# A change to a kernel

A Trainium2 kernel in raw Bass. Each change is traced through the code before it is run; then its result is given, and at the end why.

## The inputs

The reference program's inputs, by name, type and shape:

~~~text
x: float32 [8, 96, 64, 64]
L0_conv_in_proj_w: float32 [384, 96]
L0_conv_conv_w: float32 [192, 1, 4]
L0_conv_conv_b: float32 [192]
L0_conv_x_proj_w: float32 [38, 192]
L0_conv_dt_proj_w: float32 [192, 6]
L0_conv_dt_proj_b: float32 [192]
L0_conv_A_log: float32 [192, 16]
L0_conv_D: float32 [192]
L0_conv_out_proj_w: float32 [96, 192]
L0_conv_ln_gamma: float32 [96]
L0_conv_ln_beta: float32 [96]
L1_attn_Wqkv: float32 [96, 288]
L1_attn_bqkv: float32 [288]
L1_attn_Wff: float32 [96, 96]
L1_attn_bff: float32 [96]
L1_ffn_W1: float32 [384, 96]
L1_ffn_b1: float32 [384]
L1_ffn_W2: float32 [96, 384]
L1_ffn_b2: float32 [96]
~~~

## The kernel

This version passes the check below. Parts that the changes do not touch are left out, as marked.

~~~python
import numpy as np
import concourse.bass as bass
from concourse import mybir
from contextlib import ExitStack
B, C, L = 8, 96, 4096
INNER, STATE, TAPS, RANK = 192, 16, 4, 6
HEADS, HIDDEN = 6, 384
T = 512
CH = L // T
HALO = TAPS - 1
S = T + 1
LOW = 128
HIGH = INNER - LOW
NSUB = 4
QUADS = 6
QUAD = 4
BLOCKS = QUADS * QUAD
LEAD = 2
ROW = C * L // 128
GT = ROW // CH
FIRST = 3
ZS = 3
XS = 3
LINEAR = 40.0
H = T // 2
W2 = T + H
SPIN = 256
AHEAD = 2
# ... lines 29 to 34 stand in the diff
NDA = 2
FEED_PE = [("apply", 0), ("up1", 4), ("down", 5), ("var", 2), ("up0", 3), ("up2", 3), ("cen", 1)]
FEED_ACT = [("hc1", 4), ("yc", 5), ("ln", 2), ("rs", 2), ("hc0", 3), ("sq", 1), ("hc2", 3)]
FEED_DVE = [("q8", 3), ("x2", 0), ("hb0", 4), ("hb2", 4), ("hb1", 4), ("h8", 4), ("yb", 5)]
OVER = 1
def build(nc, I, cols, out):
    f32, f16 = mybir.dt.float32, mybir.dt.float16
    fp8 = mybir.dt.float8e5
    ALU = mybir.AluOpType
# ... lines 44 to 46 left out
    with ctx:
# ... lines 48 to 51 left out
        def sem(name):
            return ctx.enter_context(nc.semaphore(name))
        LAST = B * CH - 1
# ... lines 55 to 65 left out
        def place(k):
            return (k if known(k) else k.c) % CH
        def there(k):
            return not known(k) or 0 <= k <= LAST
        def early(k):
            return not known(k) or 0 <= k <= LAST - CH
        def leading(k):
            return 0 < k < CH + 1
        def inside(k):
# ... lines 75 to 80 stand in the diff
            return k * per + more if known(k) else k.first[per] + (k.c * per + more)
        def kept(k):
            return count(k, 16, 16 * (CH + 2) + 16)
        class Progress:
            def __init__(self, name, per=1, exists=there):
                self.sem, self.per, self.exists = sem(name), per, exists
            def at(self, k, n=None):
                return count(k, self.per, LEAD * self.per + (self.per if n is None else n))
        class ByBatch(Progress):
            def at(self, k, n=None):
                return batch(k) * self.per + (LEAD * self.per + (self.per if n is None else n))
        class Ahead(Progress):
            def at(self, k):
                return count(k, 1, LEAD + 1 - FIRST * CH)
        R = sb("R", [128, QUADS, QUAD, S])
        flat = R[:, :, :, :].rearrange("p s q t -> p (s q t)")
        gx = [flat[:, n * ROW:(n + 1) * ROW].rearrange("p (k t) -> p k t", t=T) for n in range(FIRST)]
        stage = flat[:, FIRST * ROW:QUADS * QUAD * S]
# ... lines 99 to 113 left out
        wz, cb, dsk, wx, one_row, dtw = (W[n] for n in ("wz_in", "conv_b", "D", "wx", "one_row", "dtw"))
# ... lines 115 to 142 left out
        Bs = sb("Bs", [128, 2, 2, T])
# ... lines 144 to 147 left out
        us = sb("us", [128, QUADS, T])
        D = sb("D", [128, NDBU, QUAD, T + 1])[:, :, :, 0:T]
        bc_d = nc.dram_tensor("bc_d", (2, 2, STATE, T), f32).ap()
        lo_d = nc.dram_tensor("lo_d", (2, 2, 32, QUAD, T), f32).ap()
# ... lines 152 to 176 left out
        Y, PB, G0, G1, G2, G3 = bank("Y"), bank("PB"), bank("G0"), bank("G1"), bank("G2"), bank("G3")
# ... lines 178 to 180 left out
        gx_in = [sem("gx_in0"), sem("gx_in1"), sem("gx_in2"), sem("gx_in3")]
        g_stats = sem("g_stats")
        s_in = sem("s_in")
        passed = sem("passed")
        x_in, xq_in = sem("x_in"), sem("xq_in")
        bc_out, sp_out = sem("bc_out"), [sem("dl_out"), sem("du_out")]
        b_in = [sem("b_in0"), sem("b_in1")]
        c_in = [sem("c_in0"), sem("c_in1")]
# ... lines 189 to 194 stand in the diff
        x1_in, th_in = sem("x1_in"), sem("th_in")
        late_x, late_t = sem("late_x"), sem("late_t")
        normed = Progress("normed")
        gset = ByBatch("gset")
        gn_mean, gn_dev = Ahead("gn_mean"), Ahead("gn_dev")
        gn_aggr, gn_mm, gn_act = ByBatch("gn_aggr"), ByBatch("gn_mm", 2), ByBatch("gn_act", 6, later)
        front_mm = Progress("front_mm", 4)
        front_ev = Progress("front_ev", 4)
        silued = Progress("silued", 2)
        back_mm = Progress("back_mm", 3)
        st_done = Progress("st_done")
        sp_done = Progress("sp_done", 3)
        dl_done, du_done = Progress("dl_done"), Progress("du_done")
        exp_done = Progress("exp_done", BLOCKS)
        b_put = Progress("b_put", 3)
        dbu_d, dbu_p = Progress("dbu_d", 3), Progress("dbu_p", 3)
        scanned = Progress("scanned", BLOCKS)
        hc_done = Progress("hc_done", QUADS)
        summed = Progress("summed", QUADS)
        skipped = Progress("skipped")
        gated = Progress("gated", 2)
        post_mm = Progress("post_mm", 6)
        post_act = Progress("post_act", 5)
        post_ln = Progress("post_ln", 2)
        post_dve = Progress("post_dve", 4)
        fold_mm, fold_ev = ByBatch("fold_mm", 4), ByBatch("fold_ev", 4, early)
        f_apply, last_tokens = sem("f_apply"), sem("last_tokens")
        f_x2, f_cen, f_sq, f_var = (Progress(n, 1, inside) for n in ("f_x2", "f_cen", "f_sq", "f_var"))
        f_ln, f_rs, f_q8 = (Progress(n, 1, inside) for n in ("f_ln", "f_rs", "f_q8"))
        f_up, f_h16, f_hb, f_h8 = (
# ... lines 225 to 233 stand in the diff
            for s in sems:
                eng.sem_inc(s.sem, LEAD * s.per)
        block = ctx.enter_context(nc.Block())
        def own_wait(eng):
            eng.sem_inc(passed, 1)
        EXP_LN, SILU = "natural_log_exp_and_others", "silu_and_others"
        PERS = (1, 2, 3, 4, 5, 6, 16, BLOCKS, 32)
        def iterations(eng, iteration, begin=-AHEAD, end=LAST + 1 + ON):
            for g in range(begin, end):
                iteration(g)
        def freed(progress, k, n=None):
            if not progress.exists(k):
# ... lines 246 to 251 stand in the diff
            for s in range(len(ks) + max(lag for _, lag in order)):
                for name, lag in order:
                    if 0 <= s - lag < len(ks):
                        steps[name](ks[s - lag])
        LEFT = list(range(LAST + 1 - CH - OVER, LAST + 1))
        LATE_CEN, LATE_VAR, LATE_UP, LATE_APPLY, LATE_DOWN = (G0, G1), G2, (DA[0], DA[1], Y), PB, G3
        def x1_of(m):
            if known(m) and m == LAST:
                return x1[:, :]
            return xt[:, m % XS, :] if early(m) else tx[:, place(m), :]
        def tokens_of(m):
            if known(m) and m == LAST:
# ... lines 264 to 269 left out
        def low(buf, s):
            return buf[:, 0:QUAD, :]
        def high(buf):
            return buf[:, QUAD:QUADS, :].unsqueeze(1).to_broadcast([128, 2, 2, T])
        def shaped(quad, s):
            return quad if s in LOWS else quad.rearrange("p (w i) t -> p w i t", i=2)
        def of_states(buf, s):
            if s in LOWS:
                h, w = LOWS[s]
                return buf[:, h, w, :].unsqueeze(1).to_broadcast([128, QUAD, T])
            return buf[:, HIGHS[s], :, :].unsqueeze(2).to_broadcast([128, 2, 2, T])
# ... lines 281 to 283 left out
        def _(sp_eng):
# ... lines 285 to 307 left out
            def load_stats(k):
                sp_eng.wait_ge(gn_dev.sem, gn_dev.at(k - 1))
# ... lines 310 to 312 left out
            def keep_x1(k):
                if not known(k) or k < LAST:
                    sp_eng.wait_ge(post_dve.sem, post_dve.at(k, 2))
# ... lines 316 to 318 left out
            def keep_th(k):
                if not known(k) or k < LAST:
                    sp_eng.wait_ge(post_dve.sem, post_dve.at(k, 3))
# ... lines 322 to 324 left out
            def spill_bc(k):
                sp_eng.wait_ge(st_done.sem, st_done.at(k))
                if there(k - 2):
                    for n in range(2):
                        sp_eng.wait_ge(b_in[n], count(k - 2, 16, 16))
                        sp_eng.wait_ge(c_in[n], count(k - 2, 16, 16))
# ... lines 331 to 336 left out
            def spill(k, w):
                done, src, spread_in = ((dl_done, dl, d_in), (du_done, du, u_in))[w]
                p = place(k) % 2
                sp_eng.wait_ge(done.sem, done.at(k))
                if there(k - 2):
                    for n in range(2):
                        sp_eng.wait_ge(spread_in[n], count(k - 2, 16, 16))
                sp_eng.dma_start(lo_d[p, w].rearrange("e i t -> (e i) t"), src[:, part(0)]).then_inc(sp_out[w], 16)
                spill_high(p, w, src)
            def first_spills():
# ... lines 347 to 349 left out
                for w, done, src in ((0, dl_done, dl), (1, du_done, du)):
                    sp_eng.wait_ge(done.sem, done.at(0))
                    sp_eng.sem_inc(sp_out[w], 16)
                    spill_high(0, w, src)
            def copies(src, n):
                return src.rearrange("e i t -> e (i t)").unsqueeze(1).to_broadcast([32, NSUB, n * T])
            def spread(k, w, n, dst, landed):
# ... lines 357 to 359 left out
                else:
                    sp_eng.wait_ge(sp_out[w], count(k, 48, 48))
                if n == 0:
                    sp_eng.dma_start(dst[:, 0:QUAD, :], copies(lo_d[p, w], QUAD)).then_inc(landed[0], 16)
                else:
                    sp_eng.dma_start(dst[:, QUAD:QUADS, :], copies(hi_d[p, w], 2)).then_inc(landed[1], 16)
            def spread_delta(k, n):
                sp_eng.wait_ge(exp_done.sem, exp_done.at(k - 1, (4, 6)[n] * QUAD))
                spread(k, 0, n, ds, d_in)
            def spread_du(k, n):
                if n == 0:
                    sp_eng.wait_ge(dbu_d.sem, dbu_d.at(k - 1))
                sp_eng.wait_ge(dbu_p.sem, dbu_p.at(k - 1, 1 + 2 * n))
                spread(k, 1, n, us, u_in)
# ... lines 374 to 376 left out
            def load_b(k, n):
                sp_eng.wait_ge(bc_out, count(k, 16, 16))
                sp_eng.wait_ge(dbu_d.sem, dbu_d.at(k - 1, 2 + n))
                sp_eng.wait_ge(dbu_p.sem, dbu_p.at(k - 1, 2 + n))
                sp_eng.dma_start(Bs[:, n, :, :].rearrange("p w t -> p (w t)"),
                                 states(place(k) % 2, 0, n)).then_inc(b_in[n], 16)
            def load_c(k, n):
                sp_eng.wait_ge(bc_out, count(k, 16, 16))
# ... lines 385 to 400 left out
            def store(m):
                sp_eng.wait_ge(f_out.sem, f_out.at(m))
# ... lines 403 to 405 left out
            def load_late():
                sp_eng.wait_ge(summed.sem, summed.at(LAST))
                sp_eng.wait_ge(x1_out, kept(LAST - 1))
                sp_eng.wait_ge(th_out, kept(LAST - 1))
# ... lines 410 to 413 left out
            def iteration(g):
# ... lines 415 to 461 left out
                if known(g) and g == LAST + 1:
                    load_late()
            iterations(sp_eng, iteration)
            for m in LEFT[OVER:]:
                sp_eng.wait_ge(f_out.sem, f_out.at(m))
                t = place(m) * T
                sp_eng.dma_start(out[batch(m), :, t:t + T], x1_of(m)).then_inc(o_out, 16)
            sp_eng.wait_ge(o_out, kept(LAST))
        @block.gpsimd
        def _(pool):
            credit(nc.gpsimd, by_pool)
            def first_delta_u():
                pool.wait_ge(dl_low, 1)
                pool.wait_ge(silued.sem, silued.at(0, 1))
                nc.gpsimd.tensor_tensor(du[:, part(0)], dl[:, part(0)], u[:, 0, part(0)], ALU.mult).then_inc(du_low, 1)
                pool.wait_ge(dl_done.sem, dl_done.at(0))
                nc.gpsimd.tensor_tensor(du[:, part(1)], dl[:, part(1)], u[:, 0, part(1)], ALU.mult).then_inc(du_done.sem, 1)
            def delta_u(k):
# ... lines 480 to 482 left out
                    pool.wait_ge(low_out[1], 16)
                pool.wait_ge(dl_done.sem, dl_done.at(k))
                pool.wait_ge(silued.sem, silued.at(k, 1))
                if there(k - 1):
                    pool.wait_ge(sp_out[1], count(k - 1, 48, 48))
                nc.gpsimd.tensor_tensor(du[:, :], dl[:, :], u[:, place(k) % 2, :], ALU.mult)\
                    .then_inc(du_done.sem, 1)
            def inputs(k, s, done=dbu_p.sem):
# ... lines 491 to 496 stand in the diff
                pool.wait_ge(scanned.sem, scanned.at(k, QUAD * (s + 1)))
                pool.wait_ge(c_in[pair(s)], count(k, 16, 16))
                nc.gpsimd.tensor_tensor(shaped(R[:, s, :, 0:T], s), shaped(R[:, s, :, 1:S], s), of_states(Cs, s),
                                        ALU.mult).then_inc(hc_done.sem, 1)
            def iteration(g):
                if there(g - 1):
                    product(g - 1, 5)
                if there(g):
# ... lines 505 to 518 left out
            def late_result(m):
                pool.wait_ge(f_yb.sem, f_yb.at(m))
                pool.wait_ge(f_x2.sem, f_x2.at(m))
                nc.gpsimd.tensor_tensor(x1_of(m), y16[:, :], x1_of(m), ALU.add).then_inc(f_out.sem, 1)
# ... lines 523 to 525 left out
        def _(act):
            credit(nc.scalar, by_act)
# ... lines 528 to 534 left out
            def chunk_mean(k):
                act.wait_ge(s_in, count(k, 16, 16 - 16 * FIRST * CH))
                if place(k) == 0:
                    act.wait_ge(gn_aggr.sem, gn_aggr.at(k - CH))
                i, j = place(k) // 2, 3 * (place(k) % 2)
                nc.scalar.activation(xg[:, :], xg[:, :], ACT.Identity, scale=1.0 / GT,
                                     accum_out=bsa[:, i, j + 1:j + 2]).then_inc(gn_mean.sem, 1)
            def chunk_dev(k):
                act.wait_ge(gn_mean.sem, gn_mean.at(k))
                i, j = place(k) // 2, 3 * (place(k) % 2)
                nc.scalar.activation(xg[:, :], xg[:, :], ACT.Square, scale=-1.0 * GT, bias=bsa[:, i, j + 1:j + 2],
                                     accum_out=bsa[:, i, j + 2:j + 3]).then_inc(gn_dev.sem, 1)
            def group_square(k, src, n):
                if n == 1:
                    act.wait_ge(gn_mm.sem, gn_mm.at(k, 1))
                    nc.scalar.activation(gt[:, 0:1], src[:, 0:1], ACT.Square).then_inc(gn_act.sem, 1)
                else:
                    act.wait_ge(gn_act.sem, gn_act.at(k, 1))
                    nc.scalar.activation(gt[:, 1:2], gt[:, 0:1], ACT.Identity,
                                         bias=mv[:, batch(k) % FIRST, 1:2]).then_inc(gn_act.sem, 1)
                    nc.scalar.activation(gt[0:C, 2:3], src[0:C, 1:2], ACT.Identity,
                                         scale=-1.0).then_inc(gn_act.sem, 1)
            def group_scale(k, src, n):
                if n == 1:
                    act.wait_ge(gn_mm.sem, gn_mm.at(k, 2))
                    nc.scalar.activation(gt[0:C, 3:4], src[0:C, 0:1], ACT.Ln,
                                         bias=epsn[0:C, :]).then_inc(gn_act.sem, 1)
                elif n == 2:
                    act.wait_ge(gn_act.sem, gn_act.at(k, 4))
                    nc.scalar.activation(gsc[:, :], gt[0:C, 3:4], ACT.Exp, scale=-0.5).then_inc(gn_act.sem, 1)
                else:
                    act.wait_ge(gn_act.sem, gn_act.at(k, 5))
                    nc.scalar.activation(gsh[:, :], gt[0:C, 2:3], ACT.Identity,
                                         scale=gsc[:, :]).then_inc(gn_act.sem, 1)
            for n in range(1, 3):
                group_square(0, G0, n)
            for n in range(1, 4):
                group_scale(0, G1, n)
            def set_batch(k):
                act.wait_ge(gn_act.sem, gn_act.at(k))
                nc.scalar.copy(cgs[:, 0:1], gsc[:, :])
                nc.scalar.copy(cgs[:, 1:2], gsh[:, :]).then_inc(gset.sem, 1)
                act.wait_ge(gset.sem, gset.at(k))
            def norm(k):
                if place(k) == 0:
                    set_batch(k)
                act.wait_ge(x_in, count(k, 16, 16))
                lo = HALO if place(k) == 0 else 0
                if lo:
                    act.wait_ge(front_mm.sem, front_mm.at(k - 1))
                    nc.scalar.copy(un[:, 0:HALO], zero[0:C, 0:HALO])
                nc.scalar.activation(un[:, lo:], un[:, lo:], ACT.Identity, bias=cgs[:, 1:2],
                                     scale=cgs[:, 0:1]).then_inc(normed.sem, 1)
            def front_evac(k, n, src):
                evac(k, n, src, n + 1)
            def evac(k, n, src, after):
                act.wait_ge(front_mm.sem, front_mm.at(k, after))
                if n == 0:
                    act.wait_ge(silued.sem, silued.at(k - 1, 1 if k == 1 else None))
                if n in (0, 3):
                    v = n // 3
                    nc.scalar.activation(raw[:, 0, part(v)], src[:, 0:T - H * v], ACT.Identity,
                                         bias=cb[:, v:v + 1]).then_inc(front_ev.sem, 1)
                else:
                    v = n - 1
                    nc.scalar.copy(raw[:, 1, part(v)], src[:, 0:T - H * v]).then_inc(front_ev.sem, 1)
            def silu_u(k, after=None):
                act.wait_ge(front_ev.sem, front_ev.at(k, after))
                act.wait_ge(skipped.sem, skipped.at(k - 2))
                act.wait_ge(du_done.sem, du_done.at(k - 2))
                nc.scalar.activation(u[:, place(k) % 2, :], raw[:, 0, :], ACT.Silu).then_inc(silued.sem, 1)
            def silu(k):
                silu_u(k)
                if there(k - ZS):
                    act.wait_ge(gated.sem, gated.at(k - ZS))
                nc.scalar.activation(z[:, k % ZS, :], raw[:, 1, :], ACT.Silu).then_inc(silued.sem, 1)
                nc.scalar.preload_act_table_set(EXP_LN)
            def state_rows(k, src):
                act.wait_ge(back_mm.sem, back_mm.at(k, 1))
                act.wait_ge(back_mm.sem, back_mm.at(k - 1))
                if there(k - 1):
                    act.wait_ge(bc_out, count(k - 1, 16, 16))
                nc.scalar.activation(st[:, :], src[:, :], ACT.Identity, bias=one_row).then_inc(st_done.sem, 1)
            def parts(k, v, src):
                act.wait_ge(back_mm.sem, back_mm.at(k, 2 + v))
                act.wait_ge(du_done.sem, du_done.at(k - 1))
                if there(k - 1):
                    act.wait_ge(sp_out[0], count(k - 1, 48, 48))
                if k == 1:
                    act.wait_ge(low_out[0], 16)
                nc.scalar.activation(dl[:, part(v)], src[:, 0:T - H * v], ACT.Exp).then_inc(sp_done.sem, 1)
            def softplus(k):
                act.wait_ge(sp_done.sem, sp_done.at(k, 2))
                nc.scalar.activation(dl[:, :], dl[:, :], ACT.Ln, bias=1.0).then_inc(sp_done.sem, 1)
            def put_b(k, s):
                if k == 0 and s == 1:
                    return
                h, w = LOWS[s]
# ... lines 633 to 640 stand in the diff
                    act.wait_ge(d_in[0 if s in LOWS else 1], count(k, 16, 16))
                act.wait_ge(scanned.sem, scanned.at(k, j + 1 - NDA))
                i = q if s in LOWS else QUAD + q % 2
                nc.scalar.activation(DA[j % NDA][:, :], ds[:, i, :], ACT.Exp,
                                     scale=A[:, j:j + 1]).then_inc(exp_done.sem, 1)
            def square(k, n, src):
                act.wait_ge(post_mm.sem, post_mm.at(k, 1 + 2 * n))
                act.wait_ge(post_mm.sem, post_mm.at(k, 2) if n else post_mm.at(k - 1, 4))
                nc.scalar.activation(sq[:, :], src[0:C, :], ACT.Square).then_inc(post_act.sem, 1)
            def inv_ln(k, n, src):
                act.wait_ge(post_mm.sem, post_mm.at(k, 2 + 2 * n))
                act.wait_ge(post_dve.sem, post_dve.at(k, 1) if n else post_dve.at(k - 1, 3))
                nc.scalar.activation(rs[:, :], src[0:C, :], ACT.Ln, bias=epsn[0:C, :]).then_inc(post_ln.sem, 1)
            def inv_std(k, n):
                act.wait_ge(post_ln.sem, post_ln.at(k, n + 1))
                nc.scalar.activation(rs[:, :], rs[:, :], ACT.Exp, scale=-0.5).then_inc(post_act.sem, 1)
            def token_copy(k, src):
                act.wait_ge(post_mm.sem, post_mm.at(k, 5))
                act.wait_ge(post_mm.sem, post_mm.at(k - 1, 6))
                nc.scalar.copy(tT[:, :, 0:C], src[:, 0:4 * C].rearrange("p (a c) -> p a c", c=C))\
                    .then_inc(post_act.sem, 1)
# ... lines 662 to 665 left out
            def inv_ln_x2(m, src):
                act.wait_ge(f_var.sem, f_var.at(m))
                act.wait_ge(f_q8.sem, f_q8.at(m - 1))
# ... lines 669 to 672 left out
            def hidden(m, n, src):
                act.wait_ge(f_up.sem, f_up.at(m, n + 1))
                act.wait_ge(f_h8.sem, f_h8.at(m - 1))
                nc.scalar.copy(h16[:, n, :], src[:, :]).then_inc(f_h16.sem, 1)
# ... lines 677 to 684 left out
                nc.scalar.activation(h8[:, :, :], h16[:, :, :], ACT.Relu, saturate=False).then_inc(f_h8.sem, 1)
            def output(m, src):
                act.wait_ge(f_down.sem, f_down.at(m))
                act.wait_ge(f_out.sem, f_out.at(m - 1))
                nc.scalar.copy(y16[:, :], src[0:C, :]).then_inc(f_y16.sem, 1)
            def output_bias(m):
                act.wait_ge(f_y16.sem, f_y16.at(m))
                nc.scalar.activation(y16[:, :], y16[:, :], ACT.Identity, bias=b2q[:, :]).then_inc(f_yb.sem, 1)
# ... lines 693 to 708 stand in the diff
                    group_square(g + 3, PB, 1)
                    group_square(g + 3, PB, 2)
                decay(g, 1, 3)
# ... lines 712 to 719 stand in the diff
                    group_scale(g + 3, PB, 3)
                put_b(g, 3)
                decay(g, 2, 2)
                square(g - 1, 0, G1)
                decay(g, 2, 3)
                norm(g + 2)
                inv_ln(g - 1, 0, G3)
                inv_std(g - 1, 0)
# ... lines 728 to 736 left out
                front_evac(g + 2, 0, G3)
                decay(g, 4, 1)
                front_evac(g + 2, 1, G1)
# ... lines 740 to 742 left out
                front_evac(g + 2, 2, G3)
# ... lines 744 to 750 left out
            def iteration(g):
                if leading(g):
# ... lines 753 to 756 left out
                if there(g + 1) and g > 0:
                    front_evac(g + 1, 3, G1)
# ... lines 759 to 772 left out
                if place(g + 3) == 0 and later(g + 3):
                    group_square(g + 3, PB, 1)
                if there(g):
                    decay(g, 1, 2)
                if place(g + 3) == 0 and later(g + 3):
                    group_square(g + 3, PB, 2)
                if there(g):
                    decay(g, 1, 3)
                if inside(g - 11):
                    output(g - 11, G1)
# ... lines 783 to 791 left out
                if place(g + 3) == 0 and later(g + 3):
                    group_scale(g + 3, PB, 1)
                if there(g):
                    decay(g, 2, 2)
                if there(g - 1):
                    square(g - 1, 0, G1)
# ... lines 798 to 807 left out
                if place(g + 3) == 0 and later(g + 3):
                    group_scale(g + 3, PB, 2)
# ... lines 810 to 813 left out
                if place(g + 3) == 0 and later(g + 3):
                    group_scale(g + 3, PB, 3)
# ... lines 816 to 823 left out
                if there(g + 2):
                    front_evac(g + 2, 0, G3)
# ... lines 826 to 832 left out
                if there(g + 2):
                    front_evac(g + 2, 1, G1)
# ... lines 835 to 838 left out
                if there(g + 2):
                    front_evac(g + 2, 2, G3)
# ... lines 841 to 870 left out
            def ending():
                k, m = LAST, LEFT[0] - 1
# ... lines 873 to 875 left out
                output(m - 1, G1)
# ... lines 877 to 882 left out
                inv_ln(k, 1, G1)
# ... lines 884 to 894 left out
            def beginning():
                nc.scalar.copy(un[:, 0:HALO], zero[0:C, 0:HALO])
                act.wait_ge(x_in, 16)
                act.wait_ge(gn_act.sem, gn_act.at(0))
                nc.scalar.activation(un[:, HALO:], un[:, HALO:], ACT.Identity, bias=gsh[:, :],
                                     scale=gsc[:, :]).then_inc(normed.sem, 1)
                nc.scalar.preload_act_table_set(SILU)
                set_batch(0)
                for v, src in enumerate((G3, G1)):
                    act.wait_ge(front_mm.sem, front_mm.at(0, 1 + v))
                    last = nc.scalar.activation(u[:, 0, part(v)], src[:, 0:T - H * v], ACT.Silu, bias=cb[:, v:v + 1])
                    if v == 0:
                        last.then_inc(front_ev.sem, 2)
                    else:
                        last.then_inc(silued.sem, 1)
# ... lines 910 to 912 left out
                for v in range(2):
                    act.wait_ge(front_mm.sem, front_mm.at(0, 3 + v))
                    nc.scalar.copy(z[:, 0, part(v)], DA[v][:, 0:T - H * v]).then_inc(front_ev.sem, 1)
                norm(1)
                parts(0, 0, G3)
                act.wait_ge(sp_done.sem, sp_done.at(0, 1))
                nc.scalar.activation(dl[:, part(0)], dl[:, part(0)], ACT.Ln, bias=1.0).then_inc(soft_low, 1)
                parts(0, 1, G0)
                act.wait_ge(sp_done.sem, sp_done.at(0, 2))
                nc.scalar.activation(dl[:, part(1)], dl[:, part(1)], ACT.Ln, bias=1.0).then_inc(sp_done.sem, 1)
# ... lines 923 to 926 left out
                act.wait_ge(front_ev.sem, front_ev.at(0))
                nc.scalar.activation(z[:, 0, :], z[:, 0, :], ACT.Silu).then_inc(silued.sem, 1)
                evac(1, 3, G1, 4)
# ... lines 930 to 934 left out
            iterations(act, iteration, 0, LAST + 1)
# ... lines 936 to 941 left out
        def _(dve):
# ... lines 943 to 947 left out
            def stats(n, parts):
                per = ROW // T // len(parts)
                if n:
                    dve.wait_ge(gn_aggr.sem, gn_aggr.at(CH * n - CH))
# ... lines 952 to 957 left out
                nc.vector.bn_aggr(mv[:, n, :], bst[:, :, :]).then_inc(gn_aggr.sem, 1)
# ... lines 959 to 964 left out
            credit(nc.vector, by_dve)
# ... lines 966 to 968 left out
            for t in range(TAPS):
                step(nc.vector.tensor_tensor(wcv[:, t, :], wxm, cwb[:, t, :], ALU.mult))
# ... lines 971 to 973 left out
            for v in range(2):
                step(nc.vector.tensor_scalar(wd[:, v, :], wd[:, v, :], dsk[:, v:v + 1], None, ALU.mult))
            step(nc.vector.tensor_scalar(wom[:, :], wom[:, :], 1.0 / C, None, ALU.mult))
            for v in range(3):
                step(nc.vector.tensor_scalar(wo[:, v, :], wo[:, v, :], wom[:, v:v + 1], None, ALU.subtract))
            step(nc.vector.tensor_scalar(w1q[:, :], w1f, 1.0, None, ALU.mult, saturate=False))
            step(nc.vector.tensor_scalar(w2q[:, :, :], w2f, 1.0, None, ALU.mult, saturate=False))
            step(nc.vector.tensor_scalar(b1h[:, :], b1f, 1.0, None, ALU.mult, saturate=False))
            step(nc.vector.tensor_scalar(b2h[:, :], b2f, 1.0, None, ALU.mult, saturate=False))
# ... lines 983 to 986 left out
            wf = PB[0:C + 1, 0:2 * C].rearrange("p (v c) -> p v c", c=C)
# ... lines 988 to 990 left out
            def aggregate(k):
                if known(k) and k < FIRST * CH:
                    return
                dve.wait_ge(gn_dev.sem, gn_dev.at(k + CH - 1))
                dve.wait_ge(gn_act.sem, gn_act.at(k - CH))
                own_wait(nc.vector)
                nc.vector.bn_aggr(mv[:, batch(k) % FIRST, :], bsa[:, :, :]).then_inc(gn_aggr.sem, 1)
            def inputs(k, s):
                dve.wait_ge(scanned.sem, scanned.at(k, QUAD * (s + 1 - NDBU)))
                if k == 0 and s == 1:
                    return
                dve.wait_ge(b_put.sem, b_put.at(k, BY_DVE[s]))
                dve.wait_ge(u_in[0], count(k, 16, 16))
# ... lines 1004 to 1009 stand in the diff
                if q == 0:
                    if k == 0 and s == 1:
                        dve.wait_ge(first_quad, 1)
                    elif s in BY_DVE:
                        dve.wait_ge(dbu_d.sem, dbu_d.at(k, BY_DVE[s]))
# ... lines 1015 to 1020 stand in the diff
            def delta(k, *src):
                for v in range(2):
                    if v or k:
                        dve.wait_ge(sp_done.sem, sp_done.at(k))
                    else:
                        dve.wait_ge(soft_low, 1)
                    last = nc.vector.scalar_tensor_tensor(out=dl[:, part(v)], in0=dl[:, part(v)],
                                                          scalar=LINEAR, in1=src[v][:, 0:T - H * v], op0=ALU.min, op1=ALU.max)
                    if k == 0 and v == 0:
                        last.then_inc(dl_low, 1)
                last.then_inc(dl_done.sem, 1)
                if known(k) and k == 0:
                    stats(2, gx_in[3:4])
            def gate(k, v):
                dve.wait_ge(summed.sem, summed.at(k, 4 + 2 * v))
                dve.wait_ge(post_mm.sem, post_mm.at(k - 1, 1))
                nc.vector.tensor_tensor(yv[:, part(v)], Y[:, 0:T - H * v], z[:, k % ZS, part(v)], ALU.mult).then_inc(gated.sem, 1)
            def scale_out(k, o):
                dve.wait_ge(post_act.sem, post_act.at(k, 2))
                nc.vector.scalar_tensor_tensor(out=o[0:C, :], in0=o[0:C, :], scalar=gam, in1=rs[:, :],
                                               op0=ALU.mult, op1=ALU.mult).then_inc(post_dve.sem, 1)
            def add_x(k, o):
                dve.wait_ge(post_dve.sem, post_dve.at(k, 1))
                dve.wait_ge(xq_in, count(k, 16, 16))
                nc.vector.scalar_tensor_tensor(out=x1[:, :], in0=o[0:C, :], scalar=bet, in1=xq[:, :],
                                               op0=ALU.add, op1=ALU.add).then_inc(post_dve.sem, 1)
            def token_norm(k, o):
                dve.wait_ge(post_act.sem, post_act.at(k, 4))
# ... lines 1049 to 1051 left out
                nc.vector.tensor_tensor(th[0:C, :], o[0:C, :], rs[:, :], ALU.mult).then_inc(post_dve.sem, 1)
            def gram(k, o):
                dve.wait_ge(post_mm.sem, post_mm.at(k, 6))
                dve.wait_ge(post_dve.sem, post_dve.at(k - 1))
                if place(k) == 0:
                    nc.vector.tensor_copy(G[:, :], o[0:C + 1, 0:C + 1]).then_inc(post_dve.sem, 1)
                else:
                    nc.vector.tensor_tensor(G[:, :], o[0:C + 1, 0:C + 1], G[:, :], ALU.add)\
                        .then_inc(post_dve.sem, 1)
            def fold(k, n, o):
                dve.wait_ge(fold_mm.sem, fold_mm.at(k, n))
                both = o[0:C + 1, 0:2 * C].rearrange("p (v c) -> p v c", c=C)
                if n == 1:
                    nc.vector.tensor_copy(ga[:, :], o[0:C + 1, 0:C]).then_inc(fold_ev.sem, 1)
                elif n == 2:
                    nc.vector.tensor_tensor(gk[:, :], o[0:C, 0:C], mask, ALU.mult).then_inc(fold_ev.sem, 1)
                elif n == 3:
                    nc.vector.tensor_copy(gp[0:C, :, :], both[0:C]).then_inc(fold_ev.sem, 1)
                else:
                    if there(k - CH - 1):
                        dve.wait_ge(f_x2.sem, f_x2.at(k - CH - 1))
                    nc.vector.tensor_copy(MT[:, batch(k) % 2, :, :], both).then_inc(fold_ev.sem, 1)
            def norm_x2(m, o):
# ... lines 1075 to 1077 left out
                nc.vector.tensor_tensor(q8[:, :], o[0:C, :], frs[:, :], ALU.mult, saturate=False).then_inc(f_q8.sem, 1)
            def result(m, o):
                dve.wait_ge(f_x2.sem, f_x2.at(m))
                dve.wait_ge(f_yb.sem, f_yb.at(m))
                nc.vector.tensor_tensor(x1_of(m), o[0:C, :], y16[:, :], ALU.add).then_inc(f_out.sem, 1)
            def iteration(g):
                if place(g + 3) == 0 and later(g + 3):
# ... lines 1085 to 1095 left out
                if place(g - 10) == 0 and early(g - 10):
                    fold(g - 10, 4, G1)
                if there(g):
                    scan(g, 0, 3)
                if inside(g - 12):
                    result(g - 12, G2)
                if there(g - 1):
                    gate(g - 1, 1)
                if there(g):
                    scan(g, 1, 0)
# ... lines 1106 to 1111 stand in the diff
                if there(g):
                    scan(g, 2, 1)
                if there(g + 1):
                    delta(g + 1, G3, G0)
                if there(g):
                    scan(g, 2, 2)
                    inputs(g, 3)
                    scan(g, 2, 3)
                if there(g - 1):
                    scale_out(g - 1, G1)
                if there(g):
                    scan(g, 3, 0)
                if there(g - 1):
                    add_x(g - 1, G1)
# ... lines 1126 to 1151 left out
            def ending():
                k, m = LAST, LEFT[0] - 1
# ... lines 1154 to 1157 left out
                gram(k - 1, PB)
# ... lines 1159 to 1164 left out
                result(m - 1, PB)
                last_copy(DA[1])
                gram(k, G1)
                for n in range(1, 5):
                    fold(LEFT[OVER], n, DA[1])
            def last_copy(src):
                dve.wait_ge(post_mm.sem, post_mm.at(LAST, 5))
                dve.wait_ge(post_mm.sem, post_mm.at(LAST - 1, 6))
                nc.vector.tensor_copy(tT[:, :, 0:C], src[:, 0:4 * C].rearrange("p (a c) -> p a c", c=C))\
                    .then_inc(last_tokens, 1)
            iterations(dve, iteration, end=LAST + 1)
# ... lines 1176 to 1198 left out
        def _(pe):
# ... lines 1200 to 1208 left out
            def group_centre(k, o):
                pe.wait_ge(gn_aggr.sem, gn_aggr.at(k))
# ... lines 1211 to 1213 left out
            def group_var(k, o):
                pe.wait_ge(gn_act.sem, gn_act.at(k, 3))
# ... lines 1216 to 1220 left out
            group_var(0, G1)
            spin(5, Y, *ones)
            pe.wait_ge(gn_act.sem, gn_act.at(0, 4))
            pe.wait_ge(w_conv, 1)
            def conv(k, v, o, taps=range(TAPS)):
                for t in taps:
                    if t == 0:
                        pe.wait_ge(normed.sem, normed.at(k))
# ... lines 1229 to 1243 left out
            def x_proj(k, o):
                pe.wait_ge(silued.sem, silued.at(k, 1))
# ... lines 1246 to 1250 left out
            def dt_proj(k, v, o):
                if k == 0 and v == 0:
                    spin(2, Y, *ones)
                pe.wait_ge(st_done.sem, st_done.at(k))
# ... lines 1255 to 1260 left out
            def sum_states(k, s):
                pe.wait_ge(hc_done.sem, hc_done.at(k, s + 1))
                if s == 0:
                    pe.wait_ge(gated.sem, gated.at(k - 1))
                for q in range(QUAD):
# ... lines 1266 to 1272 left out
            def add_skip(k, v):
                if v:
                    pe.wait_ge(gated.sem, gated.at(k, 1))
# ... lines 1276 to 1281 left out
            def out_proj(k, o):
                pe.wait_ge(gated.sem, gated.at(k))
# ... lines 1284 to 1288 left out
            def variance(k, n, o):
                pe.wait_ge(post_act.sem, post_act.at(k, 3 if n else 1))
                one(o[0:C, :], avg, sq[:, :]).then_inc(post_mm.sem, 1)
            def centre(k, o):
                pe.wait_ge(post_dve.sem, post_dve.at(k, 2))
                one(o[0:C, :], cen, x1[:, :]).then_inc(post_mm.sem, 1)
            def to_tokens(k, o):
                pe.wait_ge(post_dve.sem, post_dve.at(k, 3))
# ... lines 1297 to 1299 left out
            def gram(k, o):
                if k == LAST:
                    pe.wait_ge(last_tokens, 1)
                else:
                    pe.wait_ge(post_act.sem, post_act.at(k, 5))
# ... lines 1305 to 1307 left out
            def fold(k, n, o):
                both = o[0:C + 1, 0:2 * C].rearrange("p (v c) -> p v c", c=C)
                if n == 1:
                    pe.wait_ge(post_dve.sem, post_dve.at(k + CH - 1))
                else:
                    pe.wait_ge(fold_ev.sem, fold_ev.at(k, n - 1))
# ... lines 1314 to 1322 left out
            def landed(m):
# ... lines 1324 to 1326 left out
                elif m < LAST:
# ... lines 1328 to 1330 left out
                else:
                    pe.wait_ge(post_dve.sem, post_dve.at(m, 3))
                    pe.wait_ge(post_mm.sem, post_mm.at(m, 3))
            def centre_x2(m, o):
                if place(m) == 0:
                    pe.wait_ge(fold_ev.sem, fold_ev.at(m))
# ... lines 1337 to 1350 left out
            def up(m, n, o):
                pe.wait_ge(f_q8.sem, f_q8.at(m))
# ... lines 1353 to 1360 left out
            def iteration(g):
# ... lines 1362 to 1366 left out
                if place(g - 10) == 0 and early(g - 10):
                    freed(front_ev, g + 1, 4)
                    fold(g - 10, 4, G1)
                if inside(g - 12):
                    ((place(g - 10) == 0 and freed(fold_ev, g - 10, 3)) or freed(f_h16, g - 11, 3)
                     or freed(post_ln, g - 2, 2) or freed(f_h16, g - 11, 1) or freed(f_q8, g - 11)
                     or freed(post_dve, g - 3, 4) or freed(post_act, g - 3, 5) or freed(f_out, g - 13))
# ... lines 1374 to 1376 left out
                if there(g + 1):
                    (freed(post_dve, g - 2, 3) or (place(g - 10) == 0 and freed(fold_ev, g - 10, 1))
                     or freed(f_ln, g - 11) or freed(dl_done, g))
                    x_proj(g + 1, G0)
                if there(g - 2):
                    (freed(f_out, g - 12) or (place(g - 10) == 0 and freed(fold_ev, g - 10, 3))
                     or freed(f_h16, g - 11, 3) or freed(post_ln, g - 2, 2))
                    to_tokens(g - 2, G2)
                if place(g + 3) == 0 and later(g + 3):
                    pe.wait_ge(dbu_d.sem, dbu_d.at(g, BY_DVE[1]))
                    group_centre(g + 3, PB)
                if there(g + 1):
                    (freed(f_h16, g - 11, 2)
                     or freed(front_ev, g + 1, 3))
                    dt_proj(g + 1, 0, G3)
                if inside(g - 11):
                    ((place(g - 10) == 0 and freed(fold_ev, g - 10, 4)) or freed(front_ev, g + 1, 4)
                     or freed(front_ev, g + 1, 2)
                     or freed(post_dve, g - 2, 2) or freed(f_y16, g - 12))
                    down(g - 11, G1)
                if there(g + 1):
                    freed(st_done, g + 1)
                    dt_proj(g + 1, 1, G0)
                if there(g - 2):
                    freed(post_act, g - 2, 5)
                    gram(g - 2, G2)
                if place(g + 3) == 0 and later(g + 3):
                    group_var(g + 3, PB)
                if there(g - 1):
                    (freed(f_y16, g - 11) or (place(g - 10) == 0 and freed(fold_ev, g - 10, 4))
                     or freed(front_ev, g + 1, 4))
                    out_proj(g - 1, G1)
                if inside(g - 10):
                    freed(post_dve, g - 2, 4)
                    centre_x2(g - 10, G2)
                if there(g - 1):
                    (freed(dl_done, g + 1)
                     or freed(f_h16, g - 11, 2))
                    variance(g - 1, 0, G3)
                if inside(g - 10):
                    freed(dl_done, g + 1) or freed(st_done, g + 1) or freed(post_dve, g - 2, 3)
                    variance_x2(g - 10, G0)
                if there(g + 2):
                    freed(post_ln, g - 1, 1) or freed(dl_done, g + 1)
                    conv(g + 2, 0, G3)
                if place(g - 9) == 0 and early(g - 9):
                    freed(f_ln, g - 10) or freed(dl_done, g + 1)
# ... lines 1424 to 1426 left out
                if there(g + 2):
                    (freed(post_dve, g - 1, 2) or freed(f_y16, g - 11)
                     or (place(g - 10) == 0 and freed(fold_ev, g - 10, 4)) or freed(front_ev, g + 1, 4))
                    z_proj(g + 2, 0, G1)
                if place(g - 9) == 0 and early(g - 9):
                    freed(front_ev, g + 2, 1)
                    fold(g - 9, 2, G3)
                if there(g - 1):
                    ((place(g - 9) == 0 and freed(fold_ev, g - 9, 1)) or freed(f_ln, g - 10)
                     or freed(dl_done, g + 1))
                    centre(g - 1, G0)
                if there(g + 2):
                    (place(g - 9) == 0 and freed(fold_ev, g - 9, 2)) or freed(front_ev, g + 2, 1)
                    z_proj(g + 2, 1, G3)
                if inside(g - 10):
                    freed(f_q8, g - 10)
# ... lines 1443 to 1445 left out
                if inside(g - 10):
                    (freed(front_ev, g + 2, 3) or (place(g - 9) == 0 and freed(fold_ev, g - 9, 2))
                     or freed(front_ev, g + 2, 1) or freed(post_ln, g - 1, 1) or freed(dl_done, g + 1)
                     or freed(f_h16, g - 11, 2))
                    up(g - 10, 1, G3)
                if there(g - 1):
                    freed(f_h16, g - 10, 1) or freed(f_q8, g - 10) or freed(post_dve, g - 2, 4)
                    variance(g - 1, 1, G2)
                if there(g + 2):
                    freed(front_ev, g + 2, 2)
                    conv(g + 2, 1, G1, (0, 1))
# ... lines 1457 to 1467 left out
                if there(g + 2):
                    conv(g + 2, 1, G1, (2, 3))
            def ending():
                k, m = LAST, LEFT[0] - 1
# ... lines 1472 to 1477 left out
                gram(k - 1, PB)
                out_proj(k, DA[0])
                pe.wait_ge(post_dve.sem, post_dve.at(k - 1, 2))
                down(m - 1, G1)
                pe.wait_ge(f_h16.sem, f_h16.at(m - 1, 2))
                variance(k, 0, G3)
                pe.wait_ge(f_out.sem, f_out.at(m - 2))
                centre_x2(m, G2)
                pe.wait_ge(post_dve.sem, post_dve.at(k - 1))
                x2_tokens(m - 1, PB)
                centre(k, DA[1])
                pe.wait_ge(post_act.sem, post_act.at(k - 1, 5))
                variance_x2(m, G0)
                pe.wait_ge(f_y16.sem, f_y16.at(m - 1))
                variance(k, 1, G1)
                x2_x1(m - 1, PB)
# ... lines 1494 to 1501 left out
                gram(k, G1)
                x2_x1(m, Y)
                for n in range(1, 5):
                    fold(LEFT[OVER], n, DA[1])
                    if n < 4:
                        spin(1, G1, *weights)
                down(m, G3)
            def beginning():
                conv(0, 0, G3)
                conv(0, 1, G1)
# ... lines 1512 to 1515 left out
                pe.wait_ge(front_ev.sem, front_ev.at(0, 1))
                dt_proj(0, 0, G3)
                dt_proj(0, 1, G0)
                one(PB[0:C + 1, 0:2 * C].rearrange("p (v c) -> p v c", c=C), wfT, idcen).then_inc(w_fold, 1)
                conv(1, 0, G2)
                pe.wait_ge(front_ev.sem, front_ev.at(0))
                z_proj(1, 0, DA[0])
                z_proj(1, 1, DA[1])
                conv(1, 1, G1)
            beginning()
            iterations(pe, iteration, 0, LAST + 1)
# ... lines 1527 to 1533 left out
            def late_centre(m):
                pe.wait_ge(f_x2.sem, f_x2.at(m))
                pe.wait_ge(f_q8.sem, f_q8.at(m - 2))
# ... lines 1537 to 1546 left out
            pe.wait_ge(fold_ev.sem, fold_ev.at(LAST))
# ... lines 1548 to 1550 left out
def kernel(x, L0_conv_in_proj_w, L0_conv_conv_w, L0_conv_conv_b, L0_conv_x_proj_w, L0_conv_dt_proj_w,
# ... lines 1552 to 1567 left out
    for s in range(QUADS):
        for q in range(QUAD):
# ... lines 1570 to 1607 left out
    kept = {
        "off_group": consts["off_group"], "of_group": consts["of_group"], "A_log": np.asarray(L0_conv_A_log)[chans, states],
        "conv_b": cols_of(np.asarray(L0_conv_conv_b)[chan], 2), "wz_in": win[:, INNER + ychan],
        "wx": wx, "one_row": consts["one_row"], "dtw": dtw, "D": cols_of(np.asarray(L0_conv_D)[chan], 2),
# ... lines 1612 to 1624 left out
    def side_by_side(tensors):
        width = sum(int(np.prod(np.shape(a)[1:])) for a in tensors.values())
        whole, where, at = np.zeros((128, width), np.float32), {}, 0
# ... lines 1628 to 1648 left out
~~~

## The check

Each version is built for the chip and then run in the instruction-level simulator with its race detector on. The run must end, and the outputs must be finite and agree with the reference within bounds. A version can fail by a data race, a semaphore race, a deadlock, NaN or inf, wrong values, a read of memory that it has not written, or a refusal by the build. The simulator fills memory that was never written with NaN and refuses most reads of bytes that still belong to an earlier tile.

## Change 1, to the kernel above

~~~diff
--- before.py
+++ after.py
@@ -29,6 +29,7 @@
 ON = 5
 LOWS = {0: (0, 0), 1: (0, 1), 2: (1, 0), 3: (1, 1)}
 HIGHS = {4: 0, 5: 1}
+SHARE = 64
 BY_DVE = {0: 1, 1: 2, 3: 3}
 BY_POOL = {2: 1, 4: 2, 5: 3}
 NDBU = 3
@@ -75,6 +76,8 @@
             return 0 <= k <= LAST - CH - OVER
         def later(k):
             return not known(k) or CH <= k <= LAST
+        def shares(k):
+            return leading(k) and not (place(k + 3) == 0 and later(k + 3))
         def ahead(k):
             return not known(k) or FIRST * CH <= k <= LAST
         def count(k, per, more=0):
@@ -189,6 +192,7 @@
         d_in = [sem("d_in0"), sem("d_in1")]
         u_in = [sem("u_in0"), sem("u_in1")]
         first_quad = sem("first_quad")
+        end_b, end_d = Progress("end_b"), Progress("end_d")
         soft_low, dl_low, du_low = sem("soft_low"), sem("dl_low"), sem("du_low")
         low_out = [sem("dl_low_out"), sem("du_low_out")]
         o_out, x1_out, th_out = sem("o_out"), sem("x1_out"), sem("th_out")
@@ -225,9 +229,9 @@
             Progress("f_up", 3, inside), Progress("f_h16", 3, inside), Progress("f_hb", 3, inside),
             Progress("f_h8", 1, inside))
         f_down, f_y16, f_yb, f_out = (Progress(n, 1, inside) for n in ("f_down", "f_y16", "f_yb", "f_out"))
-        by_act = [normed, gset, gn_mean, gn_dev, gn_act, front_ev, silued, st_done, sp_done, b_put, exp_done, post_act,
+        by_act = [end_b, normed, gset, gn_mean, gn_dev, gn_act, front_ev, silued, st_done, sp_done, b_put, exp_done, post_act,
                   post_ln, f_sq, f_ln, f_rs, f_h16, f_hb, f_h8, f_y16, f_yb]
-        by_dve = [gn_aggr, dl_done, dbu_d, scanned, gated, post_dve, f_q8, f_out, fold_ev]
+        by_dve = [end_d, gn_aggr, dl_done, dbu_d, scanned, gated, post_dve, f_q8, f_out, fold_ev]
         by_pe = [gn_mm, front_mm, back_mm, summed, skipped, post_mm, fold_mm, f_x2, f_cen, f_var, f_up, f_down]
         by_pool = [du_done, dbu_p, hc_done]
         def credit(eng, sems):
@@ -246,6 +250,11 @@
                 return False
             nc.tensor.wait_ge(progress.sem, progress.at(k, n))
             return True
+        def seen(k):
+            n = 1
+            while k + n <= LAST and not shares(k + n):
+                n += 1
+            return n
         def steps_to(k, s):
             return 2 if known(k) and k == 0 and s == 3 else 1
         def skewed(ks, steps, order):
@@ -491,6 +500,10 @@
                 pool.wait_ge(scanned.sem, scanned.at(k, QUAD * (s + 1 - NDBU)))
                 pool.wait_ge(b_in[pair(s)], count(k, 16, 16))
                 pool.wait_ge(u_in[0 if s in LOWS else 1], count(k, 16, 16))
+                if s == 2 and shares(k):
+                    nc.gpsimd.tensor_tensor(D[:, 2, :, 0:T - SHARE], us[:, 0:QUAD, 0:T - SHARE],
+                                            Bs[:, 1, 0, 0:T - SHARE].unsqueeze(1).to_broadcast([128, QUAD, T - SHARE]), ALU.mult).then_inc(done, 1)
+                    return
                 nc.gpsimd.tensor_tensor(shaped(D[:, s % NDBU, :, :], s), low(us, s) if s in LOWS else high(us),
                                         of_states(Bs, s), ALU.mult).then_inc(done, 1)
             def product(k, s):
@@ -633,8 +646,14 @@
                 if s == 3 and place(k + 3) == 0 and later(k + 3):
                     act.wait_ge(gn_act.sem, gn_act.at(k + 3, 4))
                 act.wait_ge(b_in[h], count(k, 16, 16))
+                if s == 3 and shares(k):
+                    act.wait_ge(end_d.sem, end_d.at(k))
                 act.wait_ge(dbu_d.sem, dbu_d.at(k, BY_DVE[s] - steps_to(k, s)))
                 nc.scalar.copy(PB[:, :], Bs[:, h, w, :]).then_inc(b_put.sem, steps_to(k, s))
+            def put_end_b(k):
+                act.wait_ge(b_in[1], count(k, 16, 16))
+                act.wait_ge(dbu_d.sem, dbu_d.at(k, BY_DVE[1] - (1 if k == 0 else 0)))
+                nc.scalar.copy(PB[:, T - SHARE:], Bs[:, 1, 0, T - SHARE:]).then_inc(end_b.sem, seen(k))
             def decay(k, s, q):
                 j = QUAD * s + q
                 if q == 0:
@@ -693,16 +712,18 @@
             def leading_iteration(g):
                 put_b(g, 1)
                 decay(g, 0, 1)
-                front_evac(g + 1, 3, G1)
                 if there(g - 2):
                     inv_std(g - 2, 1)
                 decay(g, 0, 2)
+                front_evac(g + 1, 3, G1)
                 decay(g, 0, 3)
                 silu(g + 1)
                 decay(g, 1, 0)
                 decay(g, 1, 1)
+                decay(g, 1, 2)
+                if shares(g):
+                    put_end_b(g)
                 state_rows(g + 1, G0)
-                decay(g, 1, 2)
                 if there(g - 2):
                     token_copy(g - 2, G2)
                 if place(g + 3) == 0 and later(g + 3):
@@ -712,8 +733,8 @@
                 parts(g + 1, 0, G3)
                 decay(g, 2, 0)
                 parts(g + 1, 1, G0)
+                decay(g, 2, 1)
                 softplus(g + 1)
-                decay(g, 2, 1)
                 if place(g + 3) == 0 and later(g + 3):
                     group_scale(g + 3, PB, 1)
                     group_scale(g + 3, PB, 2)
@@ -1004,6 +1025,12 @@
                 nc.vector.tensor_tensor(D[:, s % NDBU, :, :], low(us, s),
                                         PB[:, :].unsqueeze(1).to_broadcast([128, QUAD, T]), ALU.mult)\
                     .then_inc(dbu_d.sem, steps_to(k, s))
+            def last_inputs(k):
+                dve.wait_ge(scanned.sem, scanned.at(k - 1))
+                dve.wait_ge(end_b.sem, end_b.at(k))
+                dve.wait_ge(u_in[0], count(k, 16, 16))
+                nc.vector.tensor_tensor(D[:, 2, :, T - SHARE:], us[:, 0:QUAD, T - SHARE:],
+                                        PB[:, T - SHARE:].unsqueeze(1).to_broadcast([128, QUAD, SHARE]), ALU.mult).then_inc(end_d.sem, seen(k))
             def scan(k, s, q):
                 j = QUAD * s + q
                 dve.wait_ge(exp_done.sem, exp_done.at(k, j + 1))
@@ -1015,6 +1042,8 @@
                     else:
                         dve.wait_ge(dbu_p.sem, dbu_p.at(k, BY_POOL[s]))
                     dve.wait_ge(summed.sem, summed.at(k - 1, s + 1))
+                if s == 2 and q == 0 and shares(k):
+                    dve.wait_ge(end_d.sem, end_d.at(k))
                 before = 0.0 if place(k) == 0 else R[:, s, q, T:S]
                 nc.vector.tensor_tensor_scan(R[:, s, q, 1:S], DA[j % NDA][:, :], D[:, s % NDBU, q, :], before,
                                              ALU.mult, ALU.add).then_inc(scanned.sem, 1)
@@ -1106,6 +1135,8 @@
                     scan(g, 1, 1)
                     scan(g, 1, 2)
                     scan(g, 1, 3)
+                    if shares(g):
+                        last_inputs(g)
                     scan(g, 2, 0)
                 if there(g - 2):
                     gram(g - 2, G2)
~~~

### Trace

1. The diff, hunk by hunk:
   - Constants: `SHARE = 64` is new.
   - `shares(k)`: true for `leading(k)` unless `place(k + 3) == 0 and later(k + 3)`.
   - Semaphores: `end_b`, `end_d`, each a `Progress` with per 1.
   - `by_act` gains `end_b` and `by_dve` gains `end_d`, so both get credit.
   - `seen(k)`: the increment size used on both.
   - Pool `inputs`: for s == 2 in a sharing chunk it writes only columns 0:448 of `D[:, 2]`.
   - ACT `put_b`: s == 3 also waits on `end_d`. New `put_end_b` copies `Bs[:, 1, 0, 448:]` into bank `PB`.
   - ACT `leading_iteration`, two hunks: `front_evac(g + 1, 3, G1)` moves after `decay(g, 0, 2)`, `decay(g, 1, 2)` moves before `state_rows`, `put_end_b(g)` is inserted, and `decay(g, 2, 1)` moves before `softplus`.
   - DVE: `last_inputs` multiplies the last 64 columns into `D[:, 2]`. `scan` at s 2, q 0 waits on `end_d`. The iteration calls `last_inputs(g)` before `scan(g, 2, 0)`.

2. Which chunks share? `leading` is `return 0 < k < CH + 1`, with CH = 4096 // 512 = 8, so k is 1..8. For k = 5, `place(8)` is 0 and `later(8)` holds, so 5 is excluded. The sharing chunks are 1, 2, 3, 4, 6, 7, 8. Chunk 0 does not share.

3. Do the two writers of `D[:, 2]` cover it without overlap? Pool writes 0:448 and DVE writes 448:512 of a view of width T. Both shapes are [128, 4, 448] and [128, 4, 64], and the broadcasts add the QUAD axis. Slot 2 was last read by the scans of s = 5 in chunk k-1. Pool waits `scanned.at(k, 0)` = 24k + 48, and `last_inputs` waits `scanned.at(k - 1)` = 24(k-1) + 48 + 24, the same number. The next writer of slot 2 is Pool's s = 5, behind `scanned.at(k, 12)`, after the s = 2 scans. The slot is ordered.

4. Are the operands legal? `last_inputs` takes one tensor from PSUM (`PB`) and one from SBUF (`us`), within the Trainium skill's limit of one PSUM tensor input for a VectorE instruction. Pool's form reads `us` and `Bs` and writes `D`, all SBUF. `put_end_b` writes `PB` from ScalarE as `put_b` does, and the piece ends at the same column T. The operands close here.

5. Bank `PB`: could ACT overwrite what DVE still reads? `put_end_b` waits `dbu_d.at(k, BY_DVE[1])` = `dbu_d.at(k, 2)`, which the s = 1 product raises after reading `PB`. Its later overwriter, `put_b(k, 3)`, waits `end_d.at(k)`, raised by `last_inputs` after its read. Printed PE uses of `PB` inside an iteration, `group_centre` and `group_var`, occur only when `place(g + 3) == 0`, exactly the chunk that `shares` leaves out. No collision is visible there.

6. Reloads of `Bs` and `us`: `load_b(k + 1, 1)` waits `dbu_d.at(k, 3)`. The third product waits `b_put` of s = 3, which comes after `end_d`, which comes after `end_b`. So ACT's read of `Bs[:, 1, 0]` and DVE's read of `us` have finished by then. `spread_du(k + 1, 0)` waits `dbu_d.at(k)`, the same chain. Closed, provided those waits are met.

7. Now the counts. `Progress.at(k)` is `count(k, self.per, LEAD * self.per + self.per)`, and `count` for a known k is `k * per + more`. With LEAD = 2 and per = 1, `at(k)` = k + 3. The engine loop passes plain Python integers, and `place` reads `.c` only off values that are not known, so the known branch applies.
   `credit` does `eng.sem_inc(s.sem, LEAD * s.per)`, so `end_b` and `end_d` start at 2. Check of the convention on `normed`: credit 2, plus one from `beginning` for chunk 0, gives 3 = `at(0)`; `norm(1)` makes it 4 = `at(1)`. So `at(k)` demands one increment for every chunk from 0 through k.

8. First trip of the new path, k = 1. Does anything give the unit for chunk 0? `put_end_b` is called only under `if shares(g)` in `leading_iteration`, and `shares(0)` is false by step 2. The only increments of `end_b` are the credit and `put_end_b`, since the names are new and undisturbed lines cannot mention them. Could `seen(1)` supply two? `seen` starts at n = 1 and extends forward while `not shares(k + n)`; `shares(2)` is true, so it returns 1. It never looks backward.
   After `put_end_b(1)`, `end_b` = 2 + 1 = 3. `last_inputs(1)` does `dve.wait_ge(end_b.sem, end_b.at(1))`, which is 4. The wait is one short.

9. Can a later increment lift it? The next is `put_end_b(2)`, in ACT's iteration 2. Before that ACT must pass `put_b(1, 3)`, which has `if s == 3 and shares(k): act.wait_ge(end_d.sem, end_d.at(k))` = 4. `end_d` is at 2 and rises only by `last_inputs(1)` itself, which is stuck on `end_b`. Even if `last_inputs(1)` ran, `end_d` would be 2 + 1 = 3, still below 4. DVE waits for ACT's chunk 2, and ACT waits for DVE's chunk 1.

10. Middle and last trips, for the same arithmetic: `seen(4)` = 2 skips 5, and `seen(8)` runs on to LAST = 63, giving 56. Both extend forward correctly, but every `at(k)` stays one above the total. At k = 2 the total would be 4 against 5; at k = 4, 2 + 1 + 1 + 1 + 2 = 7 meets `at(4)` = 7 only because of the forward skip. That point cannot be reached, since chunk 1 blocks first.

11. The moved ACT lines: is there an earlier stall? `decay(g, 1, 2)` is exp j = 6 and waits `scanned.at(k, 5)`; those scans precede `last_inputs` on DVE. `put_end_b` waits only on `b_in[1]` and `dbu_d` 2, which come from the s = 1 product. `decay(g, 2, 1)` is j = 9 and waits `scanned.at(1, 8)`, reachable by the end of s = 1. `front_evac` depends on PE and on `silued`; some PE lines are left out, but no outcome there can supply the missing unit of `end_b`.

12. Weighing: slots, bank ownership and reloads are ordered as printed. The counter base is wrong for chunk 0: `end_b` reaches 3 where 4 is required at k = 1, and `end_d` has the same shortfall. This is independent of schedule and occurs at the first sharing chunk, before any output could be compared. The forecast is a hang with DVE in `last_inputs(1)` and ACT held at or before `put_b(1, 3)`.

Verdict before the run: it deadlocks (chance of passing: 3 in 100).

### Result

The version deadlocked.

~~~text
DeadlockException: Deadlock detected!
simulate(): machine quiescent with 5 timeline(s) still parked — deadlock:
  Core 0: DVE waits for ACT, ACT waits for DVE.
  Core 0: DVE is stuck at I-16528 (EventSemaphore, just before kernel.py:1032): end_b (Sem130) is 3 and must be >= 4. ACT I-7050 (TensorCopy, kernel.py:656) would add 1, but comes 54 instructions after I-6959, where ACT is stuck; 5 more instructions would add to it.
  Core 0: ACT is stuck at I-6959 (EventSemaphore, just before kernel.py:652): end_d (Sem131) is 2 and must be >= 4. DVE I-16529 (TensorTensor, kernel.py:1032) would add 1, but comes 1 instruction after I-16528, where DVE is stuck; 6 more instructions would add to it.
  Core 0: PL is stuck at I-4571 (EventSemaphore, just before kernel.py:497): dl_done (Sem157) is 4 and must be >= 5. DVE I-16540 (TensorScalarPtr, kernel.py:1056) would add 1, but comes 7 instructions after I-16528, where DVE is stuck; 61 more instructions would add to it.
  Core 0: PE is stuck at I-23284 (EventSemaphore, just before kernel.py:1234): dl_done (Sem157) is 4 and must be >= 5. DVE I-16540 (TensorScalarPtr, kernel.py:1056) would add 1, but comes 7 instructions after I-16528, where DVE is stuck; 61 more instructions would add to it.
  Core 0: SP is stuck at I-162 (EventSemaphore, just before kernel.py:353): dl_done (Sem157) is 4 and must be >= 5. DVE I-16540 (TensorScalarPtr, kernel.py:1056) would add 1, but comes 7 instructions after I-16528, where DVE is stuck; 61 more instructions would add to it.
~~~

## Trying a fix

Steps 7 to 9 already found this fault: `end_b` is 3 against the 4 that DVE needs in `last_inputs(1)`, and `end_d` is 2 against ACT's 4 in `put_b(1, 3)`. The patch lets `seen`, which both semaphores share, repay chunk 0.

~~~diff
--- before.py
+++ after.py
@@ -255,4 +255,6 @@
             while k + n <= LAST and not shares(k + n):
                 n += 1
+            if not any(shares(j) for j in range(k)):
+                n += k
             return n
         def steps_to(k, s):
~~~

`seen(1)` becomes 2, so both semaphores reach 4 at chunk 1, then 5, 6, 8, 9, 10 and 66, which equals `at(LAST)`. No wait of chunks 2 to 8 is met before its own increment. The patch changes counts only. The remaining risk is a fault hidden behind the stall: the moved `front_evac` and `decay` lines against left-out PE or DVE lines, or a race on `PB`. The printed waits order that bank, so a pass is expected. Chance of passing: 85 in 100.

The patched version passed the check.

The run confirms that the counts now suffice and that the simulator saw no other fault; the patched version was not run on a chip. The patch cures the fault: the three waits keep their places and only the first increment grows, so no overlap or part of the change is given up. Lowering the number in each of those waits by one would also let these waits be met (not run), but both semaphores would then end at 65 rather than `at(LAST)` = 66, and whether a left-out line needs that last total cannot be seen. That the printed waits order `PB` rests partly on left-out PE lines.

## Why change 1 failed

A per-chunk target of plain `Progress.at` assumes a unit from every chunk since 0. This rule comes from the code, in `Progress.at` and `credit`, and the message agrees with it. Before the change no such pair existed: Pool wrote all of `D[:, 2]` for s == 2 and raised `dbu_p`, and in the chunks that now share, `dbu_d` and `b_put` guarded `PB` between the printed products. A chip would hang too: the increments that each wait needs come in the other engine's program after the wait where that engine is stuck (not run).

The trace in hindsight. The deciding work is in steps 7 to 9, and the message bears them out.

Step 10 is false where it says "every `at(k)` stays one above the total". Its own sum at k = 4 is right and contradicts that: the total of 7 meets `at(4)` = 7. At 8 the total would be 9 + 56 = 65 against `at(8)` = 11, also met. The shortfall of one holds at 1, 2, 3, 6 and 7 (8 against 9 at 6, 9 against 10 at 7). In the failing version the trips after chunk 1 are never reached; the patched version passes through them. Step 11 is also wrong in two details that do not change the outcome. The moved `front_evac(g + 1, 3, G1)` waits only on `front_mm`, because `evac` waits on `silued` only when `n == 0`. `b_in[1]` comes from the DMA in `load_b`, not from the s = 1 product; only `dbu_d` comes from that product. The stall that step 11 tested for earlier on ACT did not occur: ACT stopped at `put_b(1, 3)`. Steps 5 and 11 rested partly on left-out PE lines.

To carry over. When a new semaphore uses a per-chunk counter but is raised only in some chunks, compare the total with the wait at every chunk that waits on it, beginning with the first, and count the skipped chunks before the first raise as well as those between later raises.
